# A change to a kernel

A Trainium2 kernel in Tile for eight cores. Each change is traced through the code before it is run; then its result is given, and at the end why.

## The inputs

From the reference program:

~~~python
kernel_name = 'mk_xattn_ffn_d1_seqx_r4_ed9e60'
~~~

The reference program's inputs, by name, type and shape, before any split over the cores:

~~~text
x: bfloat16 [2, 1024, 256]
ctx_1024: bfloat16 [2, 154, 256]
L0_xattn_Wq: bfloat16 [16, 256, 16]
L0_xattn_bq: bfloat16 [16, 16]
L0_xattn_Wk: bfloat16 [16, 256, 16]
L0_xattn_bk: bfloat16 [16, 16]
L0_xattn_Wv: bfloat16 [16, 256, 16]
L0_xattn_bv: bfloat16 [16, 16]
L0_xattn_Wo: bfloat16 [256, 256]
L0_xattn_bo: bfloat16 [256]
L0_ffn_router_w: bfloat16 [8, 256]
L0_ffn_w1: bfloat16 [8, 1024, 256]
L0_ffn_w2: bfloat16 [8, 256, 1024]
~~~

## The kernel

This version passes the check below.

~~~python
from concourse import mybir
from concourse.libnrt import PhysicalAddress, get_dma_mask_from_physical, logical_to_physical_core_id
import concourse.bass as bass
BF = mybir.dt.bfloat16
F32 = mybir.dt.float32
F16 = mybir.dt.float16
ALU = mybir.AluOpType
ACTF = mybir.ActivationFunctionType
AX = mybir.AxisListType
ALL = ("core_a", "core_b", "hbm")
def input_shard_spec():
    return {
        "x": ("core_a", ("core_b", "hbm"), None),
        "ctx_1024": ("core_a", None, None),
        "L0_ffn_w1": (ALL, None, None),
        "L0_ffn_w2": (ALL, None, None),
    }
def kernel(tc, ins, outs):
    nc = tc.nc
    out = outs[0]
    x, ctx = ins["x"], ins["ctx_1024"]
    NCH = 4
    BLK = 64
    NOV = 7
    NB = 8 + NOV
    NCOL = NB * BLK
    PE, ACT, DVE, POOL = (mybir.EngineType.PE, mybir.EngineType.Activation, mybir.EngineType.DVE, mybir.EngineType.Pool)
    with (
        tc.sbuf_pool(name="sb", bufs=1) as sb,
        tc.sbuf_pool(name="wk", bufs=2) as wk,
    ):
        big_n = [0]
        big_cm, tr_cm = tc.psum_pool(name="pbig", bufs=2), tc.psum_pool(name="ptr", bufs=3)
        pbig = big_cm.__enter__()
        ptr = tr_cm.__enter__()
        wm_cm = tc.psum_pool(name="pwm", bufs=1)
        pwm = wm_cm.__enter__()
        def big():
            big_n[0] += 1
            return pbig.tile([128, 2, 512], F32, name=f"big{big_n[0]}", tag="big")
        def trp(shape, dt=BF):
            big_n[0] += 1
            return ptr.tile(list(shape), dt, name=f"tr{big_n[0]}", tag="tr")
        def small(name, shape=(128, 2, 8), dt=F32):
            return sb.tile(list(shape), dt, name=name)
        pid = nc.sync.partition_id()
        nc.scalar.preload_act_table_set("natural_log_exp_and_others")
        w12 = wk.tile([128, 2, 8, 256], BF, name="w12", tag="w12", bufs=1)
        w1n = w12[:, 0, :, :]
        w2n = w12[:, 1, :, :].rearrange("p (t a) d -> p t (a d)", t=2)
        xs = sb.tile([128, 2, 256], BF, name="xs")
        c0 = sb.tile([128, 256], BF, name="c0")
        c1 = sb.tile([32, 256], BF, name="c1")
        wqp = sb.tile([128, 16, 32], BF, name="wqp")
        wkp = sb.tile([128, 16, 32], BF, name="wkp")
        wvp = sb.tile([128, 16, 32], BF, name="wvp")
        wo = sb.tile([128, 2, 264], BF, name="wo")
        bq = sb.tile([1, 16, 32], BF, name="bq")
        bk = sb.tile([1, 16, 32], BF, name="bk")
        bv = sb.tile([1, 256], BF, name="bv")
        bo = sb.tile([1, 256], BF, name="bo")
        rwn = sb.tile([8, 256], BF, name="rwn")
        al = sb.tile([128, 2, 8, 256], BF, name="al")
        nc.vector.memset(bk[:, :, 16:32], 0.0)
        nc.vector.memset(bk[:, :, 16:17], 1.0)
        nc.vector.memset(bq[:, :, 16:32], 0.0)
        w1v = ins["L0_ffn_w1"][0, :, :].rearrange("(t p) d -> p t d", p=128)
        w2v = ins["L0_ffn_w2"][0, :, :].rearrange("(t p) h -> p t h", p=128)
        with nc.allow_non_contiguous_dma("weights are read per head"):
            nc.sync.dma_start(out=xs[:], in_=x[0, :, :].rearrange("(t p) d -> p t d", p=128))
            nc.scalar.dma_start(out=c0[:], in_=ctx[0, 0:128, :])
            nc.scalar.dma_start(out=c1[0:26, :], in_=ctx[0, 128:154, :])
            nc.sync.dma_start(out=wkp[:], in_=ins["L0_xattn_Wk"][:, :, :].rearrange("h (p j) k -> p h (j k)", j=2))
            nc.sync.dma_start(out=wqp[:], in_=ins["L0_xattn_Wq"][:, :, :].rearrange("h (p j) k -> p h (j k)", j=2))
            nc.scalar.dma_start(out=bk[:, :, 0:16], in_=ins["L0_xattn_bk"][:, :].unsqueeze(0))
            nc.scalar.dma_start(out=bq[:, :, 0:16], in_=ins["L0_xattn_bq"][:, :].unsqueeze(0))
            nc.scalar.dma_start(out=rwn[:], in_=ins["L0_ffn_router_w"][:, :])
            nc.scalar.dma_start(out=bv[:], in_=ins["L0_xattn_bv"][:, :].rearrange("h k -> (h k)").unsqueeze(0))
            nc.scalar.dma_start(out=bo[:], in_=ins["L0_xattn_bo"][:].unsqueeze(0))
            for hf in range(2):
                nc.sync.dma_start(out=w1n[:, 4 * hf:4 * hf + 4, :], in_=w1v[:, 4 * hf:4 * hf + 4, :])
                nc.sync.dma_start(out=w2n[:, :, 512 * hf:512 * hf + 512], in_=w2v[:, :, 512 * hf:512 * hf + 512])
                if hf == 0:
                    nc.sync.dma_start(out=wo[:, :, 0:256], in_=ins["L0_xattn_Wo"][:, :].rearrange("(t p) d -> p t d", p=128))
                    nc.sync.dma_start(out=wvp[:], in_=ins["L0_xattn_Wv"][:, :, :].rearrange("h (p j) k -> p h (j k)", j=2))
        send = sb.tile([128, NCH, 1024], BF, name="send")
        every = [sb.tile([128, 8, 1024], BF, name=f"every{q}") for q in range(NCH)]
        with (
            tc.collective(replica_groups=[list(range(8))], shared_outs=[e[:] for e in every] + [al[:]], sems=NCH + 2) as cc,
            tc.manual_schedule(engines={PE, ACT, DVE, POOL}),
        ):
            ident = sb.tile([128, 128], BF, name="ident")
            nc.gpsimd.memset(ident[:], 0.0)
            nc.gpsimd.affine_select(out=ident[:], in_=ident[:], compare_op=ALU.not_equal, fill=1.0,
                                    base=0, pattern=[[-1, 128]], channel_multiplier=1)
            ones = sb.tile([1, 256], BF, name="ones")
            nc.gpsimd.memset(ones[:], 1.0)
            eps = small("eps", (128, 1))
            nc.vector.memset(eps[:], 1e-5)
            wq = sb.tile([128, 2, 16, 32], BF, name="wq")
            wkk = sb.tile([128, 2, 16, 32], BF, name="wkk")
            nc.vector.memset(wkk[:, :, :, 16:32], 0.0)
            nc.vector.memset(wq[:, :, :, 16:32], 0.0)
            qT = [sb.tile([128, 256], BF, name=f"qT{g}") for g in range(4)]
            kT = [sb.tile([128, 160], BF, name=f"kT{g}") for g in range(4)]
            cT = sb.tile([128, 2, 160], BF, name="cT")
            nc.gpsimd.memset(cT[:, :, 154:160], 0.0)
            for g in range(4):
                nc.gpsimd.memset(kT[g][:, 154:160], 0.0)
            def dhalf(ap, dk):
                return ap.rearrange("p (i j) -> p j i", j=2)[:, dk, :]
            xn = sb.tile([128, 2, 256], BF, name="xn")
            st1, mv1 = small("st1", (128, 2, 6)), small("mv1", (128, 2, 2))
            lv1, rs1, sd1 = small("lv1", (128, 2)), small("rs1", (128, 2)), small("sd1", (128, 2))
            for t in range(2):
                nc.vector.bn_stats(st1[:, t, :], xs[:, t, :])
            for t in range(2):
                nc.vector.bn_aggr(mv1[:, t, :], st1[:, t, :])
            nc.scalar.activation(lv1[:], mv1[:, :, 1], ACTF.Ln, bias=eps[:])
            nc.scalar.activation(rs1[:], lv1[:], ACTF.Exp, scale=-0.5)
            for t in range(2):
                nc.vector.tensor_scalar(xn[:, t, :], xs[:, t, :], mv1[:, t, 0:1], rs1[:, t:t + 1], ALU.subtract, ALU.mult)
            pc = trp([128, 2, 160])
            for dk in range(2):
                nc.tensor.transpose(pc[:, dk, 0:128], dhalf(c0[:], dk), ident[:])
                nc.tensor.transpose(pc[:, dk, 128:154], dhalf(c1[0:26, :], dk), ident[0:26, 0:26])
            nc.scalar.copy(cT[:, :, 0:154], pc[:, :, 0:154])
            for j in range(2):
                nc.vector.tensor_copy(wkk[:, j, :, 0:16], wkp[:, :, 16 * j:16 * j + 16])
            xnT = sb.tile([128, 2, 256], BF, name="xnT")
            px = trp([128, 2, 256])
            for t in range(2):
                for dk in range(2):
                    nc.tensor.transpose(px[:, dk, t * 128:(t + 1) * 128], dhalf(xn[:, t, :], dk), ident[:])
            nc.scalar.copy(xnT[:], px[:])
            nc.scalar.activation(sd1[:], lv1[:], ACTF.Exp, scale=0.5)
            rwm, rwc = small("rwm", (8, 1)), sb.tile([8, 256], BF, name="rwc")
            for j in range(2):
                nc.vector.tensor_copy(wq[:, j, :, 0:16], wqp[:, :, 16 * j:16 * j + 16])
            pb = trp([128, 8], F32)
            for g in range(4):
                nc.tensor.matmul(pb[:, g:g + 1], bq[:, 4 * g:4 * g + 4, :].rearrange("p h k -> p (h k)"), ones[:, 0:1], start=True, stop=True)
                nc.tensor.matmul(pb[:, 4 + g:5 + g], bk[:, 4 * g:4 * g + 4, :].rearrange("p h k -> p (h k)"), ones[:, 0:1], start=True, stop=True)
            bqk = small("bqk", (128, 8))
            nc.vector.tensor_copy(bqk[:], pb[:])
            def project_k(gp):
                pk = trp([128, 2, 256], F32)
                for i in range(2):
                    g = 2 * gp + i
                    for dk in range(2):
                        nc.tensor.matmul(pk[:, i, 0:154], wkk[:, dk, 4 * g:4 * g + 4, :].rearrange("p h k -> p (h k)"), cT[:, dk, 0:154], start=(dk == 0), stop=(dk == 1))
                nc.vector.tensor_scalar(kT[2 * gp][:, 0:154], pk[:, 0, 0:154], bqk[:, 4 + 2 * gp:5 + 2 * gp], None, ALU.add)
                nc.scalar.activation(kT[2 * gp + 1][:, 0:154], pk[:, 1, 0:154], ACTF.Identity, bias=bqk[:, 5 + 2 * gp:6 + 2 * gp])
            def project_q(gp):
                pq = big()
                for i in range(2):
                    g = 2 * gp + i
                    for dk in range(2):
                        nc.tensor.matmul(pq[:, i, 0:256], wq[:, dk, 4 * g:4 * g + 4, :].rearrange("p h k -> p (h k)"), xnT[:, dk, :], start=(dk == 0), stop=(dk == 1))
                nc.vector.tensor_scalar(qT[2 * gp][:], pq[:, 0, 0:256], bqk[:, 2 * gp:2 * gp + 1], None, ALU.add)
                nc.scalar.activation(qT[2 * gp + 1][:], pq[:, 1, 0:256], ACTF.Identity, bias=bqk[:, 2 * gp + 1:2 * gp + 2])
            a0 = wk.tile([128, 4, 4, 256], BF, name="a0", tag="a0", bufs=1)
            a1 = sb.tile([128, 4, 256], BF, name="a1")
            def exp0(gp, jp):
                ps = big()
                for i in range(2):
                    for ji in range(2):
                        j, g = 2 * jp + ji, 2 * gp + i
                        nc.tensor.matmul(ps[:, ji, i * 256:(i + 1) * 256], kT[g][32 * j:32 * j + 32, 0:128], qT[g][32 * j:32 * j + 32, :], start=True, stop=True)
                nc.scalar.activation(a0[:, 2 * jp:2 * jp + 2, 2 * gp:2 * gp + 2, :].rearrange("p j g t -> p j (g t)"), ps[:], ACTF.Exp, scale=0.25)
            def exp1(jp):
                ps = big()
                for g in range(4):
                    for ji in range(2):
                        j = 2 * jp + ji
                        nc.tensor.matmul(ps[32 * g:32 * g + 32, ji, 0:256], kT[g][32 * j:32 * j + 32, 128:160], qT[g][32 * j:32 * j + 32, :], start=True, stop=True, tile_position=(32 * j, 32 * g))
                nc.scalar.activation(a1[:, 2 * jp:2 * jp + 2, :], ps[:, :, 0:256], ACTF.Exp, scale=0.25)
            def warm(n):
                pd = pwm.tile([128, 512], F32, name=f"pd{n}_{big_n[0]}", tag="pd")
                for _ in range(n):
                    nc.tensor.matmul(pd[:], ident[:], send[:, 0, 0:512], start=True, stop=True)
            def expert(q, evac):
                p = trp([128, 1024])
                for dk in range(2):
                    for i in range(2):
                        nc.tensor.transpose(p[:, dk * 256 + i * 128:dk * 256 + (i + 1) * 128], w1n[:, 2 * q + i, dk * 128:(dk + 1) * 128], ident[:])
                for i in range(2):
                    for dh in range(2):
                        nc.tensor.transpose(p[:, 512 + i * 256 + dh * 128:512 + i * 256 + (dh + 1) * 128], w2n[:, dh, (2 * q + i) * 128:(2 * q + i + 1) * 128], ident[:])
                evac(send[:, q, :], p[:])
                cc.remote_dma_broadcast_einops(every[q][:], send[:, q, :], remote_sem=cc.sems[q], repeat="R p f -> S p R f")
            onesm = sb.tile([128, 128], BF, name="onesm")
            upper = sb.tile([128, 128], BF, name="upper")
            v0 = sb.tile([128, 4, 4, 17], BF, name="v0")
            v1 = sb.tile([128, 4, 4, 17], BF, name="v1")
            nc.gpsimd.memset(onesm[:], 1.0)
            nc.gpsimd.affine_select(out=upper[:], in_=onesm[:], compare_op=ALU.is_gt, fill=0.0,
                                    base=0, pattern=[[1, 128]], channel_multiplier=-1)
            def iota(name, shape, pattern, base, dt=F32):
                tl = sb.tile(list(shape), dt, name=name)
                nc.gpsimd.iota(tl[:], pattern=pattern, base=base, channel_multiplier=0, allow_small_or_imprecise_dtypes=True)
                return tl
            io = iota("io", [128, NCOL], [[1, NCOL]], 0, F16)
            io8 = iota("io8", [128, 8], [[1, 8]], 0)
            thr2 = iota("thr2", [128, 8], [[BLK, 8]], BLK)
            thr3 = iota("thr3", [128, 3], [[BLK, 3]], BLK)
            cadd = iota("cadd", [128, 8], [[-BLK, 8]], 8 * BLK - BLK)
            e64 = iota("e64", [1, 8], [[BLK, 8]], 0, BF)
            iov = iota("iov", [1, NOV], [[1, NOV]], 0)
            pw8 = small("pw8", (1, NOV))
            for v in range(NOV):
                nc.gpsimd.memset(pw8[:, v:v + 1], float(8 ** v))
            ones8 = small("ones8", (128, 8))
            nc.gpsimd.memset(ones8[:], 1.0)
            incl9 = small("incl9", (128, 9))
            nc.gpsimd.memset(incl9[:], 0.0)
            nc.gpsimd.memset(v0[:, :, :, 16:17], 1.0)
            nc.gpsimd.memset(v1[:], 0.0)
            for g in range(4):
                nc.gpsimd.memset(v1[32 * g:32 * g + 26, :, g, 16:17], 1.0)
            project_k(0)
            project_q(0)
            project_k(1)
            project_q(1)
            nc.vector.tensor_reduce(rwm[:], rwn[:], AX.X, ALU.add)
            nc.vector.tensor_scalar(rwm[:], rwm[:], 1.0 / 256, None, ALU.mult)
            nc.vector.tensor_scalar(rwc[:], rwn[:], rwm[:], None, ALU.subtract)
            exp0(0, 0)
            rw = sb.tile([128, 2, 8], BF, name="rw")
            prw = trp([128, 2, 8])
            for dk in range(2):
                nc.tensor.transpose(prw[:, dk, :], dhalf(rwc[:], dk), ident[0:8, 0:8])
            nc.vector.tensor_copy(rw[:], prw[:])
            woT = sb.tile([128, 2, 256], BF, name="woT")
            pw = trp([128, 2, 256])
            for dk in range(2):
                for i in range(2):
                    nc.tensor.transpose(pw[:, dk, i * 128:(i + 1) * 128], dhalf(wo[:, i, 0:256], dk), ident[:])
            nc.vector.tensor_copy(woT[:], pw[:])
            exp0(0, 1)
            pbc = trp([128, 4], F32)
            for dk in range(2):
                nc.tensor.matmul(pbc[:, dk:dk + 1], bv[:, dk * 128:(dk + 1) * 128], ones[:, 0:1], start=True, stop=True)
                nc.tensor.matmul(pbc[:, 2 + dk:3 + dk], dhalf(bo[:], dk), ones[:, 0:1], start=True, stop=True)
            bcol = small("bcol", (128, 4))
            nc.vector.tensor_copy(bcol[:], pbc[:])
            pwr = trp([128, 2, 8], F32)
            for i in range(2):
                for dk in range(2):
                    nc.tensor.matmul(pwr[:, i, :], woT[:, dk, i * 128:(i + 1) * 128], rw[:, dk, :], start=(dk == 0), stop=(dk == 1))
            nc.vector.tensor_copy(wo[:, :, 256:264], pwr[:])
            expert(0, nc.vector.tensor_copy)
            exp0(1, 0)
            exp0(1, 1)
            bvb = sb.tile([128, 4, 128], BF, name="bvb")
            nc.gpsimd.tensor_copy(bvb[:], bcol[:].unsqueeze(2).to_broadcast([128, 4, 128]))
            pv = trp([128, 512], F32)
            for dk in range(2):
                nc.tensor.matmul(pv[:, 0:256].rearrange("p (h k) -> p h k", h=16), cT[:, dk, 0:128], wvp[:, :, 16 * dk:16 * dk + 16], start=(dk == 0), stop=(dk == 1))
            pv1 = trp([128, 512], F32)
            for g in range(4):
                for dk in range(2):
                    nc.tensor.matmul(pv1[32 * g:32 * g + 32, 0:64].rearrange("p (h k) -> p h k", h=4), cT[:, dk, 128:160], wvp[:, 4 * g:4 * g + 4, 16 * dk:16 * dk + 16], start=(dk == 0), stop=(dk == 1))
            nc.vector.tensor_copy(v0[:, :, :, 0:16], pv[:, 0:256].rearrange("p (g j k) -> p j g k", g=4, j=4))
            for g in range(4):
                nc.vector.tensor_copy(v1[32 * g:32 * g + 26, :, g, 0:16], pv1[32 * g:32 * g + 26, 0:64].rearrange("p (j k) -> p j k", j=4))
            exp1(0)
            pbo = trp([128, 512], F32)
            nc.tensor.matmul(pbo[:, 0:264], bvb[:, 0, :], wo[:, 0, :], start=True, stop=False, skip_group_check=True)
            nc.tensor.matmul(pbo[:, 0:264], bvb[:, 1, :], wo[:, 1, :], start=False, stop=False, skip_group_check=True)
            for dk in range(2):
                nc.tensor.matmul(pbo[:, 256:264], bvb[:, 2 + dk, :], rw[:, dk, :], start=False, stop=False, skip_group_check=True)
            nc.tensor.matmul(pbo[:, 0:256], ones[:, 0:128], bo[:], start=False, stop=True, skip_group_check=True)
            for t in range(2):
                for dk in range(2):
                    nc.tensor.matmul(pbo[:, 272 + t * 8:280 + t * 8], xnT[:, dk, t * 128:(t + 1) * 128], rw[:, dk, :], start=False, stop=(dk == 1), skip_group_check=True)
            exp1(1)
            xb = small("xb", (128, 2, 256))
            xl, blr = small("xl"), small("blr", (128, 8))
            nc.vector.tensor_tensor(xb[:], xs[:], pbo[:, 0:256].unsqueeze(1).to_broadcast([128, 2, 256]), ALU.add)
            nc.vector.tensor_copy(blr[:], pbo[:, 256:264])
            for t in range(2):
                nc.vector.scalar_tensor_tensor(xl[:, t, :], pbo[:, 272 + t * 8:280 + t * 8], sd1[:, t:t + 1], blr[:], ALU.mult, ALU.add)
            expert(1, nc.vector.tensor_copy)
            x2 = small("x2", (128, 2, 256))
            sx = small("sx", (128, 2))
            lg = small("lg")
            den = small("den", (128, 2, 16))
            on = sb.tile([128, 2, 256], BF, name="on")
            onT = sb.tile([128, 2, 256], BF, name="onT")
            def attend(check):
                po = big()
                for t in range(2):
                    pov = po[:, t, 0:272].rearrange("p (j g k) -> p j g k", j=4, g=4)
                    first = True
                    for j in range(4):
                        for g in range(4):
                            nc.tensor.matmul(pov[:, j, g, :], a0[:, j, g, t * 128:(t + 1) * 128], v0[:, j, g, :], start=first, stop=False, skip_group_check=True)
                            first = False
                    for j in range(4):
                        nc.tensor.matmul(pov[:, j, :, :].rearrange("p g k -> p (g k)"), a1[:, j, t * 128:(t + 1) * 128], v1[:, j, :, :].rearrange("p g k -> p (g k)"), start=False, stop=(j == 3), skip_group_check=True)
                rec = wk.tile([128, 2, 16], F32, name="rec", tag="rec")
                dv = po[:, :, 0:272].rearrange("p t (h k) -> p t h k", k=17)[:, :, :, 16]
                nc.vector.reciprocal(rec[:], dv)
                for t in range(2):
                    pov = po[:, t, 0:272].rearrange("p (j g k) -> p j g k", j=4, g=4)
                    nc.vector.tensor_tensor(on[:, t, :].rearrange("p (g j k) -> p j g k", g=4, j=4), pov[:, :, :, 0:16], rec[:, t, :].rearrange("p (j g) -> p j g", j=4).unsqueeze(3).to_broadcast([128, 4, 4, 16]), ALU.mult)
                    if check and t == 1:
                        nc.vector.tensor_scalar(den[:], dv, 1e-25, 1e25, ALU.max, ALU.min)
                        ok = sb.tile([128, 2, 16], BF, name="ok")
                        nc.vector.tensor_tensor(ok[:], den[:], dv, ALU.is_equal)
                    pt = trp([128, 2, 128])
                    for dk in range(2):
                        nc.tensor.transpose(pt[:, dk, :], on[:, t, dk * 128:(dk + 1) * 128], ident[:])
                    if t == 0:
                        nc.scalar.copy(onT[:, :, t * 128:(t + 1) * 128], pt[:])
                    else:
                        nc.vector.tensor_copy(onT[:, :, t * 128:(t + 1) * 128], pt[:])
                ret = None
                if check:
                    pk_ = trp([1, 32], F32)
                    nc.tensor.matmul(pk_[:], onesm[:, 0:1], ok[:].rearrange("p t h -> p (t h)"), start=True, stop=True)
                    okn = sb.tile([1, 1], mybir.dt.int32, name="okn")
                    with nc.allow_low_precision("a count below 2**24"):
                        nc.vector.tensor_reduce(okn[:], pk_[:], AX.X, ALU.add)
                    ret = nc.values_load(okn[0:1, 0:1], engines=(PE, ACT, DVE, POOL),
                                         min_val=0, max_val=4096, skip_runtime_bounds_check_because="a count of 4096 comparisons")
                pp = big()
                for t in range(2):
                    for dk in range(2):
                        nc.tensor.matmul(pp[:, t, 0:264], onT[:, dk, t * 128:(t + 1) * 128], wo[:, dk, :], start=(dk == 0), stop=(dk == 1))
                nc.vector.tensor_tensor(lg[:], pp[:, :, 256:264], xl[:], ALU.add)
                for t in range(2):
                    nc.vector.scalar_tensor_tensor(x2[:, t, :], pp[:, t, 0:256], 1.0, xb[:, t, :], ALU.mult, ALU.add, accum_out=sx[:, t:t + 1])
                return ret
            nok = attend(True)
            expert(2, nc.scalar.copy)
            with tc.If(nok < 4096):
                mpad = sb.tile([128, 2, 4, 4, 32], BF, name="mpad")
                nc.gpsimd.memset(mpad[:], 0.0)
                for t in range(2):
                    for j in range(4):
                        ps = big()
                        for g in range(4):
                            nc.tensor.matmul(ps[:, g // 2, (g % 2) * 154:(g % 2) * 154 + 154], qT[g][32 * j:32 * j + 32, t * 128:(t + 1) * 128], kT[g][32 * j:32 * j + 32, 0:154], start=True, stop=True)
                        for h in range(2):
                            nc.vector.tensor_reduce(mpad[:, t, 2 * h:2 * h + 2, j, 16], ps[:, h, 0:308].rearrange("p (i c) -> p i c", i=2), AX.X, ALU.max, negate=True)
                for g in range(4):
                    pm = trp([128, 256])
                    for t in range(2):
                        nc.tensor.transpose(pm[:, t * 128:(t + 1) * 128], mpad[:, t, g, :, :].rearrange("p j k -> p (j k)"), ident[:])
                    nc.vector.tensor_add(qT[g][:], qT[g][:], pm[:])
                for gp in range(2):
                    for jp in range(2):
                        exp0(gp, jp)
                for jp in range(2):
                    exp1(jp)
                attend(False)
            xn2 = sb.tile([128, 2, 256], BF, name="xn2")
            junk = sb.tile([128, 256], BF, name="junk")
            nm, sq, lv2, rs2, nb = (small(n, (128, 2)) for n in ("nm", "sq", "lv2", "rs2", "nb"))
            nc.scalar.mul(nm[:], sx[:], -1.0 / 256)
            for t in range(2):
                nc.scalar.activation(junk[:], x2[:, t, :], ACTF.Square, bias=nm[:, t:t + 1], accum_out=sq[:, t:t + 1])
            nc.scalar.activation(lv2[:], sq[:], ACTF.Ln, bias=eps[:], scale=1.0 / 256)
            nc.scalar.activation(rs2[:], lv2[:], ACTF.Exp, scale=-0.5)
            for t in range(2):
                nc.scalar.mul(nb[:, t:t + 1], nm[:, t:t + 1], rs2[:, t:t + 1])
                nc.scalar.activation(xn2[:, t, :], x2[:, t, :], ACTF.Identity, bias=nb[:, t:t + 1], scale=rs2[:, t:t + 1])
            warm(1)
            mx, mi = small("mx"), small("mi", dt=mybir.dt.uint32)
            for t in range(2):
                nc.vector.max(mx[:, t, :], lg[:, t, :])
            for t in range(2):
                nc.vector.max_index(mi[:, t, :], mx[:, t, :], lg[:, t, :])
            oh = small("oh", (128, 2, 2, 8))
            nc.vector.tensor_tensor(oh[:], io8[:].unsqueeze(1).unsqueeze(1).to_broadcast([128, 2, 2, 8]), mi[:, :, 0:2].unsqueeze(3).to_broadcast([128, 2, 2, 8]), ALU.is_equal)
            mask = small("mask", dt=BF)
            nc.vector.tensor_tensor(mask[:], oh[:, :, 0, :], oh[:, :, 1, :], ALU.add)
            pr = trp([128, 3, 8], F32)
            nc.tensor.matmul(pr[:, 0, :], ones[:, 0:128], e64[:], start=True, stop=False, skip_group_check=True)
            nc.tensor.matmul(pr[:, 1, :], ones[:, 0:128], e64[:], start=False, stop=False, skip_group_check=True)
            nc.tensor.matmul(pr[:, 2, :], onesm[:], mask[:, 0, :], start=False, stop=False, skip_group_check=True)
            nc.tensor.matmul(pr[:, 2, :], onesm[:], mask[:, 1, :], start=False, stop=False, skip_group_check=True)
            nc.tensor.matmul(pr[:, 0, :], upper[:], mask[:, 0, :], start=False, stop=False, skip_group_check=True)
            nc.tensor.matmul(pr[:, 1, :], onesm[:], mask[:, 0, :], start=False, stop=False, skip_group_check=True)
            nc.tensor.matmul(pr[:, 1, :], upper[:], mask[:, 1, :], start=False, stop=True, skip_group_check=True)
            warm(5)
            cmp3, ov, offs = small("cmp3", (128, 8, 3)), small("ov", (128, 8)), small("offs", (128, 8))
            ge, posf, pp = small("ge"), small("posf"), small("pp", (128, 2, 2, 8))
            pos = small("pos", (128, 2, 2))
            le, lr, lp, li = small("le", (1, NOV, 8)), small("lr", (1, NOV)), small("lp", (1, NOV)), small("li", (1, 1), mybir.dt.int32)
            nc.vector.tensor_tensor(cmp3[:], pr[:, 2, :].unsqueeze(2).to_broadcast([128, 8, 3]), thr3[:].unsqueeze(1).to_broadcast([128, 8, 3]), ALU.is_gt)
            nc.vector.tensor_tensor(ge[:], pr[:, 0:2, :], thr2[:].unsqueeze(1).to_broadcast([128, 2, 8]), ALU.is_ge)
            nc.vector.tensor_reduce(ov[:], cmp3[:], AX.X, ALU.add)
            nc.vector.tensor_tensor_scan(incl9[:, 1:9], ones8[:], ov[:], 0.0, ALU.mult, ALU.add)
            nc.vector.scalar_tensor_tensor(offs[:], incl9[:, 0:8], float(BLK), cadd[:], ALU.mult, ALU.add)
            nc.vector.tensor_tensor(le[:], incl9[0:1, 1:9].unsqueeze(1).to_broadcast([1, NOV, 8]), iov[:].unsqueeze(2).to_broadcast([1, NOV, 8]), ALU.is_le)
            nc.vector.tensor_tensor(ge[:], ge[:], offs[:].unsqueeze(1).to_broadcast([128, 2, 8]), ALU.mult)
            nc.vector.tensor_reduce(lr[:], le[:], AX.X, ALU.add)
            nc.vector.tensor_tensor(posf[:], ge[:], pr[:, 0:2, :], ALU.add)
            nc.vector.scalar_tensor_tensor(lp[:], lr[:], 7.0, pw8[:], ALU.min, ALU.mult)
            nc.vector.tensor_tensor(pp[:], oh[:], posf[:].unsqueeze(2).to_broadcast([128, 2, 2, 8]), ALU.mult)
            with nc.allow_low_precision("a sum of seven octal digits, below 2**24"):
                nc.vector.tensor_reduce(li[:], lp[:], AX.X, ALU.add)
            nc.vector.tensor_reduce(pos[:], pp[:], AX.X, ALU.add)
            expert(3, nc.scalar.copy)
            dl, ex = small("dl", (128, 2, 9)), small("ex", (128, 2, 9))
            nc.gpsimd.tensor_tensor(dl[:, :, 0:8], lg[:], mx[:, :, 0:1].to_broadcast([128, 2, 8]), ALU.subtract)
            nc.gpsimd.tensor_tensor(dl[:, :, 8], mx[:, :, 1], mx[:, :, 0], ALU.subtract)
            nc.gpsimd.tensor_tensor(dl[:], dl[:], rs2[:].unsqueeze(2).to_broadcast([128, 2, 9]), ALU.mult)
            nc.scalar.activation(ex[:].rearrange("p t e -> p (t e)"), dl[:].rearrange("p t e -> p (t e)"), ACTF.Exp)
            for q in range(NCH):
                cc.wait_inc(cc.sems[q], 16, acquire=[every[q][:]])
            wm_cm.__exit__(None, None, None)
            tr_cm.__exit__(None, None, None)
            big_cm.__exit__(None, None, None)
            with (
                tc.psum_pool(name="py", bufs=1, reuse_waits="tile") as py,
                tc.psum_pool(name="ph", bufs=4, reuse_waits="tile") as php,
            ):
                ys = [py.tile([128, 512], F32, name=f"y{i}") for i in range(4)]
                stg = [wk.tile([128, NOV, 1024], BF, name=f"stg{q}", tag="stg", bufs=3) for q in range(NCH)]
                gm = sb.tile([128, 8, 256], BF, name="gm")
                sl = wk.tile([128, 2, 2, NCOL], BF, name="sl", tag="w12", bufs=1)
                sel = [sl[:, t, :, :] for t in range(2)]
                gv = wk.tile([128, 4, NCOL], BF, name="gv", tag="a0", bufs=1)
                xg = sb.tile([128, 2, NCOL], BF, name="xg")
                parts = ((0, 8), (8, NB))
                hgs = {}
                def php_tile(dt=F32):
                    big_n[0] += 1
                    return php.tile([128, 512 if dt == F32 else 1024], dt, name=f"ph{big_n[0]}", tag="ph")
                def weights(q, b):
                    return every[q][:, b, :] if b < 8 else stg[q][:, b - 8, :]
                def select(part):
                    lo, hi = parts[part][0] * BLK, parts[part][1] * BLK
                    for t in range(2):
                        for c in range(2):
                            nc.vector.tensor_scalar(sel[t][:, c, lo:hi], io[:, lo:hi], pos[:, t, c:c + 1], None, ALU.is_equal)
                def gather(part, dk):
                    lo, hi = parts[part][0] * BLK, parts[part][1] * BLK
                    pg = php_tile()
                    for t in range(2):
                        for c in range(2):
                            nc.tensor.matmul(pg[:, 0:hi - lo], xn2[:, t, dk * 128:(dk + 1) * 128], sel[t][:, c, lo:hi], start=(t == 0 and c == 0), stop=(t == 1 and c == 1))
                    if dk == 0:
                        nc.scalar.copy(xg[:, dk, lo:hi], pg[:, 0:hi - lo])
                    else:
                        nc.vector.tensor_copy(xg[:, dk, lo:hi], pg[:, 0:hi - lo])
                def stage(q, lo=0, hi=NOV):
                    for v in range(lo, hi):
                        nc.vector.tensor_copy(stg[q][:, v, :], every[q][:, bass.ds(oexp[v], 1), :].rearrange("p o f -> p (o f)"))
                def up(part, q):
                    lo, hi = parts[part]
                    w = (hi - lo) * BLK
                    for i in range(2):
                        ph = php_tile()
                        for b in range(lo, hi):
                            for dk in range(2):
                                nc.tensor.matmul(ph[:, (b - lo) * BLK:(b - lo + 1) * BLK], weights(q, b)[:, dk * 256 + i * 128:dk * 256 + (i + 1) * 128],
                                                 xg[:, dk, b * BLK:(b + 1) * BLK], start=(dk == 0), stop=(dk == 1))
                        hg = wk.tile([128, 512], BF, name=f"hg{q}_{i}_{part}", tag=f"hg{part}", bufs=6 if part == 0 else 4)
                        nc.scalar.activation(hg[:, 0:w], ph[:, 0:w], ACTF.Gelu)
                        hgs[q, i, part] = hg
                def down(part, q):
                    for i in range(2):
                        for b in range(*parts[part]):
                            p, o = b // 2, b % 2
                            nc.tensor.matmul(ys[p // 2][o * 64:o * 64 + 64, (p % 2) * 256:(p % 2) * 256 + 256],
                                             hgs[q, i, part][:, (b % 8) * BLK:(b % 8 + 1) * BLK], weights(q, b)[:, 512 + i * 256:512 + (i + 1) * 256],
                                             start=(q == 0 and i == 0 and p % 2 == 0), stop=(q == NCH - 1 and i == 1), skip_group_check=True)
                select(0)
                select(1)
                octal = nc.values_load(li[0:1, 0:1], engines=[DVE], min_val=0, max_val=8 ** NOV - 1,
                                       skip_runtime_bounds_check_because="seven octal digits, each a count clamped to 7")
                oexp = [(octal >> (3 * v)) & 7 for v in range(NOV)]
                gather(0, 0)
                gather(0, 1)
                up(0, 0)
                stage(0)
                gather(1, 0)
                gather(1, 1)
                up(0, 1)
                up(0, 2)
                stage(1)
                down(0, 0)
                down(0, 1)
                up(1, 0)
                up(1, 1)
                up(0, 3)
                sme, gt = small("sme", (128, 2)), small("gt", (128, 2, 2))
                nc.vector.tensor_reduce(sme[:], ex[:, :, 0:8], AX.X, ALU.add)
                nc.vector.reciprocal(gt[:, :, 0], sme[:])
                nc.vector.tensor_tensor(gt[:, :, 1], ex[:, :, 8], gt[:, :, 0], ALU.mult)
                gs = []
                for t in range(2):
                    ga, gb, gg = gv[:, 0, :], gv[:, 1, :], gv[:, 2 + t, :]
                    nc.vector.tensor_scalar(ga, io[:], pos[:, t, 0:1], gt[:, t, 0:1], ALU.is_equal, ALU.mult)
                    nc.vector.tensor_scalar(gb, io[:], pos[:, t, 1:2], gt[:, t, 1:2], ALU.is_equal, ALU.mult)
                    nc.gpsimd.tensor_tensor(gg, ga, gb, ALU.add)
                    gs.append(gg)
                stage(2)
                down(1, 0)
                stage(3)
                down(0, 2)
                down(1, 1)
                for hf in range(2):
                    pt = php_tile(BF)
                    ptv = pt[:].rearrange("p (c t) -> p c t", c=4)
                    for ci in range(4):
                        c = 4 * hf + ci
                        n = 128 if c < 7 else 64
                        for t in range(2):
                            nc.tensor.transpose(ptv[0:n, ci, t * 128:(t + 1) * 128], gs[t][:, c * 128:c * 128 + n], ident[:])
                    if hf == 0:
                        nc.vector.tensor_copy(gm[:, 0:4, :], ptv[:, 0:4, :])
                    else:
                        nc.vector.tensor_copy(gm[:, 4:7, :], ptv[:, 0:3, :])
                        nc.vector.tensor_copy(gm[0:64, 7, :], ptv[0:64, 3, :])
                up(1, 2)
                up(1, 3)
                down(0, 3)
                yb = [sb.tile([128, 512], BF, name=f"yb{i}") for i in range(4)]
                nc.vector.tensor_copy(yb[0][:], ys[0][:])
                nc.vector.tensor_copy(yb[1][:], ys[1][:])
                down(1, 2)
                down(1, 3)
                nc.scalar.copy(yb[2][:, 0:256], ys[2][:, 0:256])
                nc.vector.tensor_copy(yb[2][:, 256:512], ys[2][:, 256:512])
                nc.scalar.copy(yb[3][:, 0:256], ys[3][:, 0:256])
                nc.vector.tensor_copy(yb[3][0:64, 256:512], ys[3][0:64, 256:512])
                res = sb.tile([128, 2, 256], BF, name="res")
                for t in range(2):
                    po2 = php_tile()
                    for c in range(8):
                        n = 128 if c < 7 else 64
                        nc.tensor.matmul(po2[:, 0:256], gm[0:n, c, t * 128:(t + 1) * 128], yb[c // 2][0:n, (c % 2) * 256:(c % 2) * 256 + 256], start=(c == 0), stop=(c == 7))
                    nc.vector.tensor_add(res[:, t, :], po2[:, 0:256], x2[:, t, :])
                ov_ = out[:, :, :].rearrange("b s d -> (b s) d").rearrange("(r t p) d -> p t r d", r=8, p=128)
                for t in range(2):
                    for arm in tc.SwitchCoreId([POOL]):
                        rank, me = arm.logical % 8, int(arm) % 128
                        chip = arm.logical - rank
                        root = logical_to_physical_core_id(chip, arm.node_id_4)
                        pa = PhysicalAddress.from_phys(root, node_id=arm.node_id_4)
                        cc.remote_dma(al[:, t, rank, :], res[:, t, :], remote_sem=cc.sems[NCH + t], pid=pa.pnc, routing_id=pa.rid,
                                      dma_engine_mask=get_dma_mask_from_physical(me, root))
                        if rank == 0:
                            total = sum(get_dma_mask_from_physical(logical_to_physical_core_id(chip + r, arm.node_id_4), root).bit_count() for r in range(8))
                            cc.wait_inc(cc.sems[NCH + t], total, acquire=[al[:, t, :, :]])
                with tc.If(pid < 1):
                    for t in range(2):
                        nc.sync.dma_start(out=ov_[:, t], in_=al[:, t, :, :])
~~~

## The check

Each version is built for the chip and then run in the instruction-level simulator with its race detector on. The run must end, and the outputs must be finite and agree with the reference within bounds. A version can fail by a data race, a semaphore race, a deadlock, NaN or inf, wrong values, a read of memory that it has not written, or a refusal by the build. The simulator fills memory that was never written with NaN and refuses most reads of bytes that still belong to an earlier tile. Tile gives a tile its slot at its first write; tiles of one tag take their slots in the order in which the code first writes them, while other ready work may be reordered; a deadlock over slots is found when the kernel is built.

## Change 1, to the kernel above

~~~diff
--- before.py
+++ after.py
@@ -69,19 +69,19 @@
         with nc.allow_non_contiguous_dma("weights are read per head"):
             nc.sync.dma_start(out=xs[:], in_=x[0, :, :].rearrange("(t p) d -> p t d", p=128))
             nc.scalar.dma_start(out=c0[:], in_=ctx[0, 0:128, :])
+            nc.sync.dma_start(out=wkp[:], in_=ins["L0_xattn_Wk"][:, :, :].rearrange("h (p j) k -> p h (j k)", j=2))
             nc.scalar.dma_start(out=c1[0:26, :], in_=ctx[0, 128:154, :])
-            nc.sync.dma_start(out=wkp[:], in_=ins["L0_xattn_Wk"][:, :, :].rearrange("h (p j) k -> p h (j k)", j=2))
             nc.sync.dma_start(out=wqp[:], in_=ins["L0_xattn_Wq"][:, :, :].rearrange("h (p j) k -> p h (j k)", j=2))
-            nc.scalar.dma_start(out=bk[:, :, 0:16], in_=ins["L0_xattn_bk"][:, :].unsqueeze(0))
-            nc.scalar.dma_start(out=bq[:, :, 0:16], in_=ins["L0_xattn_bq"][:, :].unsqueeze(0))
-            nc.scalar.dma_start(out=rwn[:], in_=ins["L0_ffn_router_w"][:, :])
-            nc.scalar.dma_start(out=bv[:], in_=ins["L0_xattn_bv"][:, :].rearrange("h k -> (h k)").unsqueeze(0))
-            nc.scalar.dma_start(out=bo[:], in_=ins["L0_xattn_bo"][:].unsqueeze(0))
+            nc.sync.dma_start(out=bk[:, :, 0:16], in_=ins["L0_xattn_bk"][:, :].unsqueeze(0))
+            nc.sync.dma_start(out=bq[:, :, 0:16], in_=ins["L0_xattn_bq"][:, :].unsqueeze(0))
             for hf in range(2):
                 nc.sync.dma_start(out=w1n[:, 4 * hf:4 * hf + 4, :], in_=w1v[:, 4 * hf:4 * hf + 4, :])
                 nc.sync.dma_start(out=w2n[:, :, 512 * hf:512 * hf + 512], in_=w2v[:, :, 512 * hf:512 * hf + 512])
                 if hf == 0:
+                    nc.sync.dma_start(out=rwn[:], in_=ins["L0_ffn_router_w"][:, :])
                     nc.sync.dma_start(out=wo[:, :, 0:256], in_=ins["L0_xattn_Wo"][:, :].rearrange("(t p) d -> p t d", p=128))
+                    nc.sync.dma_start(out=bv[:], in_=ins["L0_xattn_bv"][:, :].rearrange("h k -> (h k)").unsqueeze(0))
+                    nc.sync.dma_start(out=bo[:], in_=ins["L0_xattn_bo"][:].unsqueeze(0))
                     nc.sync.dma_start(out=wvp[:], in_=ins["L0_xattn_Wv"][:, :, :].rearrange("h (p j) k -> p h (j k)", j=2))
         send = sb.tile([128, NCH, 1024], BF, name="send")
         every = [sb.tile([128, 8, 1024], BF, name=f"every{q}") for q in range(NCH)]
@@ -176,18 +176,20 @@
                         nc.tensor.matmul(ps[32 * g:32 * g + 32, ji, 0:256], kT[g][32 * j:32 * j + 32, 128:160], qT[g][32 * j:32 * j + 32, :], start=True, stop=True, tile_position=(32 * j, 32 * g))
                 nc.scalar.activation(a1[:, 2 * jp:2 * jp + 2, :], ps[:, :, 0:256], ACTF.Exp, scale=0.25)
             def warm(n):
-                pd = pwm.tile([128, 512], F32, name=f"pd{n}_{big_n[0]}", tag="pd")
+                pd = trp([128, 512], F32)
                 for _ in range(n):
                     nc.tensor.matmul(pd[:], ident[:], send[:, 0, 0:512], start=True, stop=True)
-            def expert(q, evac):
-                p = trp([128, 1024])
+            turned = {}
+            def turn(q):
+                p = turned[q] = trp([128, 1024]) if q < 3 else pwm.tile([128, 1024], BF, name="turn3", tag="pd")
                 for dk in range(2):
                     for i in range(2):
                         nc.tensor.transpose(p[:, dk * 256 + i * 128:dk * 256 + (i + 1) * 128], w1n[:, 2 * q + i, dk * 128:(dk + 1) * 128], ident[:])
                 for i in range(2):
                     for dh in range(2):
                         nc.tensor.transpose(p[:, 512 + i * 256 + dh * 128:512 + i * 256 + (dh + 1) * 128], w2n[:, dh, (2 * q + i) * 128:(2 * q + i + 1) * 128], ident[:])
-                evac(send[:, q, :], p[:])
+            def share(q, evac):
+                evac(send[:, q, :], turned[q][:])
                 cc.remote_dma_broadcast_einops(every[q][:], send[:, q, :], remote_sem=cc.sems[q], repeat="R p f -> S p R f")
             onesm = sb.tile([128, 128], BF, name="onesm")
             upper = sb.tile([128, 128], BF, name="upper")
@@ -222,10 +224,13 @@
             project_q(0)
             project_k(1)
             project_q(1)
+            exp0(0, 0)
+            exp0(0, 1)
             nc.vector.tensor_reduce(rwm[:], rwn[:], AX.X, ALU.add)
             nc.vector.tensor_scalar(rwm[:], rwm[:], 1.0 / 256, None, ALU.mult)
             nc.vector.tensor_scalar(rwc[:], rwn[:], rwm[:], None, ALU.subtract)
-            exp0(0, 0)
+            turn(0)
+            share(0, nc.vector.tensor_copy)
             rw = sb.tile([128, 2, 8], BF, name="rw")
             prw = trp([128, 2, 8])
             for dk in range(2):
@@ -237,20 +242,18 @@
                 for i in range(2):
                     nc.tensor.transpose(pw[:, dk, i * 128:(i + 1) * 128], dhalf(wo[:, i, 0:256], dk), ident[:])
             nc.vector.tensor_copy(woT[:], pw[:])
-            exp0(0, 1)
             pbc = trp([128, 4], F32)
             for dk in range(2):
                 nc.tensor.matmul(pbc[:, dk:dk + 1], bv[:, dk * 128:(dk + 1) * 128], ones[:, 0:1], start=True, stop=True)
                 nc.tensor.matmul(pbc[:, 2 + dk:3 + dk], dhalf(bo[:], dk), ones[:, 0:1], start=True, stop=True)
             bcol = small("bcol", (128, 4))
             nc.vector.tensor_copy(bcol[:], pbc[:])
+            exp0(1, 0)
             pwr = trp([128, 2, 8], F32)
             for i in range(2):
                 for dk in range(2):
                     nc.tensor.matmul(pwr[:, i, :], woT[:, dk, i * 128:(i + 1) * 128], rw[:, dk, :], start=(dk == 0), stop=(dk == 1))
             nc.vector.tensor_copy(wo[:, :, 256:264], pwr[:])
-            expert(0, nc.vector.tensor_copy)
-            exp0(1, 0)
             exp0(1, 1)
             bvb = sb.tile([128, 4, 128], BF, name="bvb")
             nc.gpsimd.tensor_copy(bvb[:], bcol[:].unsqueeze(2).to_broadcast([128, 4, 128]))
@@ -281,7 +284,8 @@
             nc.vector.tensor_copy(blr[:], pbo[:, 256:264])
             for t in range(2):
                 nc.vector.scalar_tensor_tensor(xl[:, t, :], pbo[:, 272 + t * 8:280 + t * 8], sd1[:, t:t + 1], blr[:], ALU.mult, ALU.add)
-            expert(1, nc.vector.tensor_copy)
+            turn(1)
+            share(1, nc.vector.tensor_copy)
             x2 = small("x2", (128, 2, 256))
             sx = small("sx", (128, 2))
             lg = small("lg")
@@ -299,6 +303,8 @@
                             first = False
                     for j in range(4):
                         nc.tensor.matmul(pov[:, j, :, :].rearrange("p g k -> p (g k)"), a1[:, j, t * 128:(t + 1) * 128], v1[:, j, :, :].rearrange("p g k -> p (g k)"), start=False, stop=(j == 3), skip_group_check=True)
+                if check:
+                    turn(2)
                 rec = wk.tile([128, 2, 16], F32, name="rec", tag="rec")
                 dv = po[:, :, 0:272].rearrange("p t (h k) -> p t h k", k=17)[:, :, :, 16]
                 nc.vector.reciprocal(rec[:], dv)
@@ -323,18 +329,20 @@
                     okn = sb.tile([1, 1], mybir.dt.int32, name="okn")
                     with nc.allow_low_precision("a count below 2**24"):
                         nc.vector.tensor_reduce(okn[:], pk_[:], AX.X, ALU.add)
+                pp = big()
+                for t in range(2):
+                    for dk in range(2):
+                        nc.tensor.matmul(pp[:, t, 0:264], onT[:, dk, t * 128:(t + 1) * 128], wo[:, dk, :], start=(dk == 0), stop=(dk == 1))
+                if check:
+                    share(2, nc.vector.tensor_copy)
+                    turn(3)
                     ret = nc.values_load(okn[0:1, 0:1], engines=(PE, ACT, DVE, POOL),
                                          min_val=0, max_val=4096, skip_runtime_bounds_check_because="a count of 4096 comparisons")
-                pp = big()
-                for t in range(2):
-                    for dk in range(2):
-                        nc.tensor.matmul(pp[:, t, 0:264], onT[:, dk, t * 128:(t + 1) * 128], wo[:, dk, :], start=(dk == 0), stop=(dk == 1))
                 nc.vector.tensor_tensor(lg[:], pp[:, :, 256:264], xl[:], ALU.add)
                 for t in range(2):
                     nc.vector.scalar_tensor_tensor(x2[:, t, :], pp[:, t, 0:256], 1.0, xb[:, t, :], ALU.mult, ALU.add, accum_out=sx[:, t:t + 1])
                 return ret
             nok = attend(True)
-            expert(2, nc.scalar.copy)
             with tc.If(nok < 4096):
                 mpad = sb.tile([128, 2, 4, 4, 32], BF, name="mpad")
                 nc.gpsimd.memset(mpad[:], 0.0)
@@ -404,7 +412,7 @@
             with nc.allow_low_precision("a sum of seven octal digits, below 2**24"):
                 nc.vector.tensor_reduce(li[:], lp[:], AX.X, ALU.add)
             nc.vector.tensor_reduce(pos[:], pp[:], AX.X, ALU.add)
-            expert(3, nc.scalar.copy)
+            share(3, nc.scalar.copy)
             dl, ex = small("dl", (128, 2, 9)), small("ex", (128, 2, 9))
             nc.gpsimd.tensor_tensor(dl[:, :, 0:8], lg[:], mx[:, :, 0:1].to_broadcast([128, 2, 8]), ALU.subtract)
             nc.gpsimd.tensor_tensor(dl[:, :, 8], mx[:, :, 1], mx[:, :, 0], ALU.subtract)
@@ -438,16 +446,14 @@
                     for t in range(2):
                         for c in range(2):
                             nc.vector.tensor_scalar(sel[t][:, c, lo:hi], io[:, lo:hi], pos[:, t, c:c + 1], None, ALU.is_equal)
-                def gather(part, dk):
-                    lo, hi = parts[part][0] * BLK, parts[part][1] * BLK
+                def gather(lo, hi, evac):
+                    n = hi - lo
                     pg = php_tile()
-                    for t in range(2):
-                        for c in range(2):
-                            nc.tensor.matmul(pg[:, 0:hi - lo], xn2[:, t, dk * 128:(dk + 1) * 128], sel[t][:, c, lo:hi], start=(t == 0 and c == 0), stop=(t == 1 and c == 1))
-                    if dk == 0:
-                        nc.scalar.copy(xg[:, dk, lo:hi], pg[:, 0:hi - lo])
-                    else:
-                        nc.vector.tensor_copy(xg[:, dk, lo:hi], pg[:, 0:hi - lo])
+                    for dk in range(2):
+                        for t in range(2):
+                            for c in range(2):
+                                nc.tensor.matmul(pg[:, dk * n:dk * n + n], xn2[:, t, dk * 128:(dk + 1) * 128], sel[t][:, c, lo:hi], start=(t == 0 and c == 0), stop=(t == 1 and c == 1))
+                    evac(xg[:, :, lo:hi], pg[:, 0:2 * n].rearrange("p (k c) -> p k c", k=2))
                 def stage(q, lo=0, hi=NOV):
                     for v in range(lo, hi):
                         nc.vector.tensor_copy(stg[q][:, v, :], every[q][:, bass.ds(oexp[v], 1), :].rearrange("p o f -> p (o f)"))
@@ -464,8 +470,11 @@
                         nc.scalar.activation(hg[:, 0:w], ph[:, 0:w], ACTF.Gelu)
                         hgs[q, i, part] = hg
                 def down(part, q):
-                    for i in range(2):
-                        for b in range(*parts[part]):
+                    lo, hi = parts[part]
+                    order = [(i, b) for i in range(2) for b in range(lo, hi)]
+                    if q == NCH - 1:
+                        order = [(i, b) for p in range(lo // 2, (hi + 1) // 2) for i in range(2) for b in range(2 * p, min(2 * p + 2, hi))]
+                    for i, b in order:
                             p, o = b // 2, b % 2
                             nc.tensor.matmul(ys[p // 2][o * 64:o * 64 + 64, (p % 2) * 256:(p % 2) * 256 + 256],
                                              hgs[q, i, part][:, (b % 8) * BLK:(b % 8 + 1) * BLK], weights(q, b)[:, 512 + i * 256:512 + (i + 1) * 256],
@@ -475,12 +484,12 @@
                 octal = nc.values_load(li[0:1, 0:1], engines=[DVE], min_val=0, max_val=8 ** NOV - 1,
                                        skip_runtime_bounds_check_because="seven octal digits, each a count clamped to 7")
                 oexp = [(octal >> (3 * v)) & 7 for v in range(NOV)]
-                gather(0, 0)
-                gather(0, 1)
+                gather(0, 256, nc.scalar.copy)
+                gather(256, 512, nc.vector.tensor_copy)
                 up(0, 0)
                 stage(0)
-                gather(1, 0)
-                gather(1, 1)
+                gather(512, 768, nc.scalar.copy)
+                gather(768, NCOL, nc.vector.tensor_copy)
                 up(0, 1)
                 up(0, 2)
                 stage(1)
@@ -526,17 +535,18 @@
                 nc.vector.tensor_copy(yb[1][:], ys[1][:])
                 down(1, 2)
                 down(1, 3)
-                nc.scalar.copy(yb[2][:, 0:256], ys[2][:, 0:256])
-                nc.vector.tensor_copy(yb[2][:, 256:512], ys[2][:, 256:512])
-                nc.scalar.copy(yb[3][:, 0:256], ys[3][:, 0:256])
+                nc.scalar.copy(yb[2][:], ys[2][:])
+                nc.vector.tensor_copy(yb[3][:, 0:256], ys[3][:, 0:256])
                 nc.vector.tensor_copy(yb[3][0:64, 256:512], ys[3][0:64, 256:512])
                 res = sb.tile([128, 2, 256], BF, name="res")
-                for t in range(2):
-                    po2 = php_tile()
-                    for c in range(8):
-                        n = 128 if c < 7 else 64
-                        nc.tensor.matmul(po2[:, 0:256], gm[0:n, c, t * 128:(t + 1) * 128], yb[c // 2][0:n, (c % 2) * 256:(c % 2) * 256 + 256], start=(c == 0), stop=(c == 7))
-                    nc.vector.tensor_add(res[:, t, :], po2[:, 0:256], x2[:, t, :])
+                pos2 = [php_tile(), php_tile()]
+                for lo, hi in ((0, 4), (4, 8)):
+                    for t in range(2):
+                        for c in range(lo, hi):
+                            n = 128 if c < 7 else 64
+                            nc.tensor.matmul(pos2[t][:, 0:256], gm[0:n, c, t * 128:(t + 1) * 128], yb[c // 2][0:n, (c % 2) * 256:(c % 2) * 256 + 256], start=(c == 0), stop=(c == 7))
+                        if hi == 8:
+                            nc.vector.tensor_add(res[:, t, :], pos2[t][:, 0:256], x2[:, t, :])
                 ov_ = out[:, :, :].rearrange("b s d -> (b s) d").rearrange("(r t p) d -> p t r d", r=8, p=128)
                 for t in range(2):
                     for arm in tc.SwitchCoreId([POOL]):
~~~

### Trace

1. Hunks in order.
 - Loads: `wkp` is issued earlier; `bk`, `bq`, `rwn`, `bv`, `bo` move from the scalar to the sync queue. Same buffers and shapes.
 - `warm` takes its tile from `trp` (tag `tr`, 3 slots). `expert` splits into `turn` (PE transposes into `turned[q]`) and `share` (evacuation into `send[:, q, :]`, broadcast on `cc.sems[q]`). `turn(3)` uses `pwm`, tag `pd`.
 - `exp0` calls move ahead; `turn(0)`/`share(0)` come before `prw`.
 - `attend`: `turn(2)` after the `po` matmuls; `pp` before `values_load`; then `share(2)` on DVE and `turn(3)`.
 - `share(3)` replaces `expert(3)`.
 - `gather(lo, hi, evac)` puts both dk halves in one bank.
 - `down` reorders its matmuls at q = 3.
 - `yb[2]` and `yb[3]` get new evacuation engines; the last products use two `php` tiles, `pos2`.

2. Loads. Do the moved DMAs still write every byte before its reader? `bk[:, :, 0:16]` and `bq[:, :, 0:16]` are DMA-written, columns 16:32 come from the DVE memsets, and `pb` reads all 32. `rwn` is first read by `tensor_reduce(rwm[:], rwn[:], ...)`, `bv` and `bo` by `pbc`. Each read names the tile the DMA writes, so the tracked dependency gives it a semaphore wait whichever queue issued the DMA. Nothing upstream of a sync DMA depends on compute, so a later place on the queue can only delay. Closed.

3. Sizes. `turn3` is 1024 bf16 = 2048 bytes, one bank; `pd` was 512 fp32 = 2048 bytes. Banks: big 2 × 2 = 4, `tr` 3, `pd` 1, total 8. `warm` no longer writes tag `pd`, so `turn3` is its only tile and waits for no slot. It lives from `turn(3)` across the If to `share(3)`; nothing in the If uses `pwm`.

4. `turn(0)`. The order is `exp0(0,0)`, `exp0(0,1)`, the DVE work on `rwn`, then eight transposes and `share(0)`'s DVE copy. The tile is evacuated before `prw` is needed by DVE, so its slot frees in program order. `big` in that stretch: `project_q(0)`, `project_q(1)`, `exp0(0,0)`, `exp0(0,1)`. The third needs the first released; that was read by DVE and ACT in `project_q(0)`, ahead of the new instructions on both queues. `exp0(1,0)` before `pwr` touches `big` only. Closed.

5. Does `attend(True)` deadlock over `tr`? First writes on PE: `turn(2)`, `pt` for t=0, `pt` for t=1, `pk_`. The `turn(2)` tile is read only by `share(2)`, which on DVE follows `tensor_reduce(okn[:], pk_[:], ...)`. Three slots hold `turn(2)`, `pt0`, `pt1`; `pk_` needs a fourth placing. If it had to take the slot of `turn(2)`, DVE would be waiting for `pk_` and `pk_` for DVE, a cycle. Slots come out of a free pool instead: `pt0` is released after `nc.scalar.copy(onT[:, :, 0:128], pt[:])`, which depends only on PE transposes of `on` at t=0. Thus `pk_` takes the slot of `pt0` (or of `pt1` after its DVE copy, which also precedes the reduce). The cycle needs strict rotation, which the printed code does not state. This remains the riskiest place.

6. `pp` before `values_load`. `big` slots: `po` and `pp`, with the `exp1(1)` tile before them. `pp` needs the slot of `exp1(1)` (ACT Exp, already required by `a1` before the `po` matmuls). PE then runs `turn(3)` and its register load, which waits for `okn`; DVE produces it without needing anything later on PE. DVE's `share(2)` needs only `turn(2)`. POOL issues the broadcast of chunk 2 after the DVE copy, then loads its register. `ret` is None before the branch and set inside it; `attend(False)` skips both turns. No cycle.

7. In the If, `pm` and `pt` use `tr`; `pk_` and `turn(2)` were evacuated before DVE reached it. Afterwards `warm(1)`, `pr`, `warm(5)` take three slots; the warm tiles have no reader and are released by their own matmuls. They read `send[:, 0, 0:512]`, written by `share(0)`. Closed.

8. Semaphores: each q has one broadcast per core, on `cc.sems[q]`, and the waits at 16 are untouched. `w12` is last read by `turn(3)`; `sl`, the next tile of that tag, is first written in `select(0)`, later, so the slot is released in time.

9. `gather`. First call: n = 256, dk=0 fills columns 0:256, dk=1 256:512. Does the second start flag destroy the first half? The Trainium skill's PSUM page says `first_mm` clears bits over the bank and not data; the dk=0 group has finished its four matmuls, so its sums stay. Last call: 960 − 768 = 192, 384 columns, viewed as [128, 2, 192] against `xg[:, :, 768:960]`. The four calls cover 0:960. `up(0, 0)` follows the first two; `up(1, 0)` follows all. `select` covers 0:512 and 512:960. Closed.

10. `down` at q = 3. Part 0: p = 0..3, pairs b = 2p, 2p+1 for i = 0 then 1. Part 1: p = 4..7, p = 7 giving only b = 14. Counts are 16 and 14, as before. Start occurs only at q = 0, whose order is unchanged: p even starts each bank and quadrant half, p odd finds clear bits and overwrites. At q = 3 the odd p accumulates after the even p's stop; the skill page says `last_mm` acts like 0, and the group check is skipped. The sums are the same.

11. `ys[2]` holds p = 4, 5, all 128 partitions and 512 columns written, so the full ACT copy reads nothing unwritten. `ys[3]`: p = 6 full, p = 7 only partitions 0:64; the DVE copies match. ACT and DVE read different banks.

12. `pos2`: two of four `ph` tiles. t=0 c 0..3, t=1 c 0..3, then c 4..7 for each. Two open groups sit in two banks, so neither start clears the other. c = 7 uses 64 rows, as `yb[3]` and `gm` provide. Earlier `ph` tiles have their ACT or DVE readers ahead. The adds come at hi = 8, after c = 7.

13. Weighing: values, flags, slots and semaphores close. The riskiest new access is `pk_` while `turn(2)` is held, closed by the ACT copy of `pt` into `onT` that frees a slot; a rotating allocator would make it a deadlock. The forecast is a pass.

Verdict before the run: it passes the check (chance of passing: 80 in 100).

### Result

The version passed the check.

## Why change 1 passed

A near version deadlocked:

~~~text
concourse.bass_interp.DeadlockException: Deadlock detected!
Tile tr38_584 (needed by I-525, BassTileConditionalBlock from kernel.py::346) is waiting for a slot of tag 'tr' of pool 'ptr' (bufs=3); only 1 of that tag's slots is held (by tr29_507), but this control-flow block can't start until as many are free as its body uses.
If the tiles on a line above must be live at the same time, raise bufs= for their tag or give some of them another tag.
Core 0, ins I-712, InstActivation from kernel.py::370 deadlocked waiting for instruction I-704, InstTensorScalarPtr from kernel.py::343 to complete in instruction I-712
[cut]
~~~

From that version to this one:

~~~diff
--- before.py
+++ after.py
@@ -177,10 +177,10 @@
                 nc.scalar.activation(a1[:, 2 * jp:2 * jp + 2, :], ps[:, :, 0:256], ACTF.Exp, scale=0.25)
             def warm(n):
-                pd = pwm.tile([128, 512], F32, name=f"pd{n}_{big_n[0]}", tag="pd")
+                pd = trp([128, 512], F32)
                 for _ in range(n):
                     nc.tensor.matmul(pd[:], ident[:], send[:, 0, 0:512], start=True, stop=True)
             turned = {}
             def turn(q):
-                p = turned[q] = trp([128, 1024])
+                p = turned[q] = trp([128, 1024]) if q < 3 else pwm.tile([128, 1024], BF, name="turn3", tag="pd")
                 for dk in range(2):
                     for i in range(2):
~~~

The break point is the turned block of chunk 3. `turn(3)` writes it inside `attend(True)`, but `share(3, nc.scalar.copy)` reads it only after `with tc.If(nok < 4096):`, so its slot stays held across the If.

The If body itself takes `tr` tiles: `pm = trp([128, 256])` in its loop over g, and `pt` in `attend(False)`. The near version's message gives the rule: the block "can't start until as many are free as its body uses". It reports one `tr` slot held, by `tr29_507`, which is the chunk 3 tile of `p = turned[q] = trp([128, 1024])`: `big()` and `trp()` share one counter, and `turn(3)` makes the 29th call. The waiting `tr38_584` is the first `pm`, after the eight `ps` tiles of the If body. Its releasing copy comes after the block in the written order, which `tc.manual_schedule` keeps on ACT, so the block waits for a slot that only later code frees.

This version writes `pwm.tile([128, 1024], BF, name="turn3", tag="pd")` for q = 3. Nothing in the If uses `pwm`, so all three `tr` slots can be free when the block starts: `turn(2)` is evacuated by `share(2, nc.vector.tensor_copy)`, `pk_` by the `okn` reduce, and both `pt` tiles by the copies into `onT`, all before it.

`warm` moved to `trp`, so `pd` has one tile only.

On a chip. No chip run of this version is shown, and a pass in the simulator leaves that open.

The trace in hindsight. The forecast was right. Step 3 decided it: "nothing in the If uses `pwm`" is the fact that separates this version from the deadlocked one, and step 7 adds that `pk_` and `turn(2)` were evacuated before the block.



Step 13 ranked `pk_` in step 5 as the riskiest place; the near version's run puts the known danger at the tile held across the If. Neither step 3 nor step 7 states the block's rule, that it needs its slots free before it starts. Step 5 left slot rotation open; the pass settles that no such cycle arises.

To carry over. When a PSUM tile's write and its last read move to opposite sides of a `tc.If`, check whether the If body takes tiles of the same tag, because, as the message puts it, the block "can't start until as many are free as its body uses". A tag that the body does not use avoids that wait.
